# Rayleigh-quotient stage of the largest-eigenvalue estimate: S·v moved from one-column PE matmuls to a broadcast of v and DVE row reductions, with the lambda chain moved to the next pair

A Trainium2 kernel in raw Bass, reviewed for correctness before it was run.

## The reference

~~~python
import numpy as np
import jax
import jax.numpy as jnp
def _softmax(x, axis=-1):
    return jax.nn.softmax(x, axis=axis)
def _gelu(x):
    return jax.nn.gelu(x, approximate=True)
def _silu(x):
    return jax.nn.silu(x)
def _sigmoid(x):
    return jax.nn.sigmoid(x)
def _layernorm(x, axis=-1, eps=1e-05):
    m = jnp.mean(x, axis=axis, keepdims=True)
    v = jnp.var(x, axis=axis, keepdims=True)
    return (x - m) / jnp.sqrt(v + eps)
def _scatter_add(tgt, idx, src, axis=0):
    return tgt.at[idx].add(src)
def _segment_sum(src, seg, n):
    return jax.ops.segment_sum(src, seg, n)
kernel_name = 'mk_adj_preln_d2_adj_r2_7d0e90'
def setup_inputs(seed: int=0):
    np.random.seed(seed)
    _w = jnp.asarray
    def _rec_inputs():
        import jax
        import jax.numpy as jnp
        _gk = jax.random.key(seed)
        x = 7.22e-05 + 1 * jax.random.normal(jax.random.fold_in(_gk, 1), (16, 512, 128), jnp.float32)
        _a = jax.random.bernoulli(jax.random.fold_in(_gk, 2), 0.03125, (512, 512))
        _a = jnp.logical_or(_a, jnp.swapaxes(_a, -1, -2))
        _a = jnp.logical_or(_a, jnp.eye(512, dtype=bool))
        _af = _a.astype(jnp.float32)
        _af = _af * jax.random.uniform(jax.random.fold_in(_gk, 3), (512, 512), jnp.float32, 0.05, 0.000976562)
        adj = _af
        return (x, adj)
    x, adj = _rec_inputs()
    def _L0_gnn_setup():
        import jax, jax.numpy as jnp
        import numpy as np
        N_STEPS = 8
        SPATIAL_SCALE = 1.0
        key = jax.random.key(seed)
        ks = jax.random.split(key, 6)
        B, N, D = (32, 512, 128)
        x = jax.random.normal(ks[0], (B, N, D), dtype=jnp.float32)
        adj_mx = jax.random.uniform(ks[1], (N, N), dtype=jnp.float32) / N
        alpha_train = jnp.ones((N,), dtype=jnp.float32)
        w = jnp.eye(D, dtype=jnp.float32) + 0.01 * jax.random.normal(ks[2], (D, D), dtype=jnp.float32)
        d = jax.random.uniform(ks[3], (D,), dtype=jnp.float32)
        fc_in_w = jax.random.normal(ks[4], (D, D), dtype=jnp.float32) * (1.0 / np.sqrt(D))
        fc_in_b = jnp.zeros((D,), dtype=jnp.float32)
        return {'x': x, 'adj_mx': adj_mx, 'alpha_train': alpha_train, 'w': w, 'd': d, 'fc_in_w': fc_in_w, 'fc_in_b': fc_in_b, 'vt': 0}
    _L0_gnn_all = _L0_gnn_setup()
    _L0_gnn_in = {k: v for k, v in _L0_gnn_all.items() if k in ('alpha_train', 'w', 'd', 'fc_in_w', 'fc_in_b')}
    del _L0_gnn_all
    def _L1_gnn_setup():
        import jax, jax.numpy as jnp
        import numpy as np
        EPS_LN = 1e-05
        def _layernorm(x, g, b):
            mu = x.mean(-1, keepdims=True)
            var = ((x - mu) ** 2).mean(-1, keepdims=True)
            return (x - mu) / jnp.sqrt(var + EPS_LN) * g + b
        key = jax.random.key(seed)
        B, N, D, H = (4, 1024, 128, 4)
        hid = int(D * 2.0)
        ks = jax.random.split(key, 12)
        x = jax.random.normal(ks[0], (B, N, D), jnp.float32)
        Au = jax.random.uniform(ks[1], (N, N)) < 0.004
        A = jnp.logical_or(Au, Au.T)
        A = A.at[jnp.arange(N), jnp.arange(N)].set(False)
        Af = A.astype(jnp.float32)
        deg = Af.sum(axis=1)
        L = jnp.diag(deg) - Af
        adjacency = Af + jnp.eye(N, dtype=jnp.float32)
        s = lambda k, sh, f: jax.random.normal(k, sh, jnp.float32) * f
        sc = 1.0 / np.sqrt(D)
        Wc = s(ks[2], (D, D), sc)
        bc = jnp.zeros((D,), jnp.float32)
        Wq = s(ks[3], (D, D), sc)
        Wk = s(ks[4], (D, D), sc)
        Wv = s(ks[5], (D, D), sc)
        Wo = s(ks[6], (D, D), sc)
        bo = jnp.zeros((D,), jnp.float32)
        W1 = s(ks[7], (D, hid), sc)
        b1 = jnp.zeros((hid,), jnp.float32)
        W2 = s(ks[8], (hid, D), 1.0 / np.sqrt(hid))
        b2 = jnp.zeros((D,), jnp.float32)
        g1 = jnp.ones((D,), jnp.float32)
        be1 = jnp.zeros((D,), jnp.float32)
        g2 = jnp.ones((D,), jnp.float32)
        be2 = jnp.zeros((D,), jnp.float32)
        g3 = jnp.ones((D,), jnp.float32)
        be3 = jnp.zeros((D,), jnp.float32)
        return dict(x=x, L=L, adjacency=adjacency, Wc=Wc, bc=bc, g1=g1, be1=be1, Wq=Wq, Wk=Wk, Wv=Wv, Wo=Wo, bo=bo, g2=g2, be2=be2, W1=W1, b1=b1, W2=W2, b2=b2, g3=g3, be3=be3)
    _L1_gnn_all = _L1_gnn_setup()
    _L1_gnn_in = {k: v for k, v in _L1_gnn_all.items() if k in ('Wc', 'bc', 'g1', 'be1', 'Wq', 'Wk', 'Wv', 'Wo', 'bo', 'g2', 'be2', 'W1', 'b1', 'W2', 'b2', 'g3', 'be3')}
    del _L1_gnn_all
    return {'x': x, 'adj': adj, 'L0_gnn_alpha_train': _L0_gnn_in['alpha_train'], 'L0_gnn_w': _L0_gnn_in['w'], 'L0_gnn_d': _L0_gnn_in['d'], 'L0_gnn_fc_in_w': _L0_gnn_in['fc_in_w'], 'L0_gnn_fc_in_b': _L0_gnn_in['fc_in_b'], 'L1_gnn_Wc': _L1_gnn_in['Wc'], 'L1_gnn_bc': _L1_gnn_in['bc'], 'L1_gnn_g1': _L1_gnn_in['g1'], 'L1_gnn_be1': _L1_gnn_in['be1'], 'L1_gnn_Wq': _L1_gnn_in['Wq'], 'L1_gnn_Wk': _L1_gnn_in['Wk'], 'L1_gnn_Wv': _L1_gnn_in['Wv'], 'L1_gnn_Wo': _L1_gnn_in['Wo'], 'L1_gnn_bo': _L1_gnn_in['bo'], 'L1_gnn_g2': _L1_gnn_in['g2'], 'L1_gnn_be2': _L1_gnn_in['be2'], 'L1_gnn_W1': _L1_gnn_in['W1'], 'L1_gnn_b1': _L1_gnn_in['b1'], 'L1_gnn_W2': _L1_gnn_in['W2'], 'L1_gnn_b2': _L1_gnn_in['b2'], 'L1_gnn_g3': _L1_gnn_in['g3'], 'L1_gnn_be3': _L1_gnn_in['be3']}
def reference(x, adj, L0_gnn_alpha_train, L0_gnn_w, L0_gnn_d, L0_gnn_fc_in_w, L0_gnn_fc_in_b, L1_gnn_Wc, L1_gnn_bc, L1_gnn_g1, L1_gnn_be1, L1_gnn_Wq, L1_gnn_Wk, L1_gnn_Wv, L1_gnn_Wo, L1_gnn_bo, L1_gnn_g2, L1_gnn_be2, L1_gnn_W1, L1_gnn_b1, L1_gnn_W2, L1_gnn_b2, L1_gnn_g3, L1_gnn_be3):
    import jax
    import jax.numpy as jnp
    def _L0_gnn_ref(x, adj_mx, alpha_train, w, d, fc_in_w, fc_in_b, vt):
        import jax, jax.numpy as jnp
        import numpy as np
        N_STEPS = 8
        SPATIAL_SCALE = 1.0
        x0 = jax.lax.stop_gradient(x)
        h = jnp.einsum('bnd,ed->bne', x, fc_in_w) + fc_in_b
        alph = jax.nn.sigmoid(alpha_train)[:, None]
        d_clamped = jnp.clip(d, 0.0, 1.0)
        w_eff = w * d_clamped @ w.T
        dt = jnp.float32(SPATIAL_SCALE / N_STEPS)
        def euler_step(h, _):
            ax = jnp.einsum('nm,bmd->bnd', adj_mx, h)
            f = alph * 0.5 * (ax - h) + h @ w_eff - h + x0
            return (h + dt * f, None)
        h, _ = jax.lax.scan(euler_step, h, None, length=N_STEPS)
        return h
    def _L1_gnn_ref(x, L, adjacency, Wc, bc, g1, be1, Wq, Wk, Wv, Wo, bo, g2, be2, W1, b1, W2, b2, g3, be3):
        import jax, jax.numpy as jnp
        import numpy as np
        EPS_LN = 1e-05
        def _layernorm(x, g, b):
            mu = x.mean(-1, keepdims=True)
            var = ((x - mu) ** 2).mean(-1, keepdims=True)
            return (x - mu) / jnp.sqrt(var + EPS_LN) * g + b
        B, N, D = x.shape
        H = 4
        hd = D // H
        eig = jnp.linalg.eigvalsh(L)
        lam_max = eig[-1] + 1e-08
        L_norm = 2.0 * L / lam_max - jnp.eye(N, dtype=L.dtype)
        xp = jnp.einsum('mn,bnf->bmf', L_norm, x)
        h = xp @ Wc + bc
        h = _layernorm(h, g1, be1)
        h = jax.nn.relu(h)
        x1 = h + x
        q = (x1 @ Wq).reshape(B, N, H, hd).transpose(0, 2, 1, 3)
        k = (x1 @ Wk).reshape(B, N, H, hd).transpose(0, 2, 1, 3)
        v = (x1 @ Wv).reshape(B, N, H, hd).transpose(0, 2, 1, 3)
        scores = jnp.einsum('bhnd,bhmd->bhnm', q, k) / np.sqrt(hd).astype(np.float32)
        scores = jnp.where(adjacency[None, None] > 0, scores, jnp.float32(-1000000000.0))
        attn = jax.nn.softmax(scores, axis=-1)
        o = jnp.einsum('bhnm,bhmd->bhnd', attn, v)
        o = o.transpose(0, 2, 1, 3).reshape(B, N, D)
        o = o @ Wo + bo
        x2 = _layernorm(x1 + o, g2, be2)
        m = jax.nn.gelu(x2 @ W1 + b1, approximate=False) @ W2 + b2
        return _layernorm(x2 + m, g3, be3)
    h = jnp.maximum(_layernorm(x, axis=-1), 0.0)
    x = x + _L0_gnn_ref(h, adj, L0_gnn_alpha_train, L0_gnn_w, L0_gnn_d, L0_gnn_fc_in_w, L0_gnn_fc_in_b, 0)
    h = jnp.maximum(_layernorm(x, axis=-1), 0.0)
    x = x + _L1_gnn_ref(h, adj, adj, L1_gnn_Wc, L1_gnn_bc, L1_gnn_g1, L1_gnn_be1, L1_gnn_Wq, L1_gnn_Wk, L1_gnn_Wv, L1_gnn_Wo, L1_gnn_bo, L1_gnn_g2, L1_gnn_be2, L1_gnn_W1, L1_gnn_b1, L1_gnn_W2, L1_gnn_b2, L1_gnn_g3, L1_gnn_be3)
    return x
_drawn_inputs = setup_inputs
def setup_inputs(seed=0):
    import zlib
    import numpy as np
    out = dict(_drawn_inputs(seed))
    spreads = {'L0_gnn_alpha_train': (1.0, 0.6),
     'L0_gnn_fc_in_b': (0.0, 0.1),
     'L1_gnn_bc': (0.0, 0.1),
     'L1_gnn_g1': (1.0, 0.2),
     'L1_gnn_be1': (0.0, 0.1),
     'L1_gnn_bo': (0.0, 0.1),
     'L1_gnn_g2': (1.0, 0.2),
     'L1_gnn_be2': (0.0, 0.1),
     'L1_gnn_b1': (0.0, 0.318),
     'L1_gnn_b2': (0.0, 0.1),
     'L1_gnn_g3': (1.0, 0.2),
     'L1_gnn_be3': (0.0, 0.1)}
    factors = {}
    for name, (base, spread) in spreads.items():
        noise = np.random.default_rng([zlib.crc32(name.encode()), seed]).standard_normal(out[name].shape)
        drawn = base * np.exp(spread * noise) if base else spread * noise
        out[name] = jnp.asarray(drawn.astype(out[name].dtype))
    for name, factor in factors.items():
        out[name] = (out[name] * factor).astype(out[name].dtype)
    return out
~~~

## The kernel before

This version passed the check below.

Parts that the change does not touch are left out, as marked.

~~~python
from contextlib import ExitStack
from math import comb
import concourse.bass as bass
from concourse import mybir
F32 = mybir.dt.float32
F32R = mybir.dt.float32r
BF16 = mybir.dt.bfloat16
ALU = mybir.AluOpType
ACT = mybir.ActivationFunctionType
AX = mybir.AxisListType
BATCH, N, D = 16, 512, 128
P = 128
NT = N // P
STEPS = 8
DT = 1.0 / STEPS
HEADS = 4
HD = D // HEADS
HID = 2 * D
HT = HID // P
EPS = 1e-5
GROUP = 3
MASKED = 1e30
TINY = 1e-15
BC, G1, BE1, BO, G2, BE2, B2, G3, BE3 = range(9)
ROWS = 9
UNITS = NT * HEADS
# ... lines 27 to 29 left out
        return
    eng.wait_ge(semaphore, value)
def squaring_at(p, place):
    if not 0 <= p <= LAST_SQUARED or place not in SQUARES[p]:
        return None
    i = SQUARES[p].index(place)
    q = sum(len(rows) for rows in SQUARES[:p]) // NT + i // NT
    return q, q % 2, i % NT
def trace_at(p, place):
    if not 0 <= p <= LAST_SQUARED or place not in TRACES[p]:
        return None
    return sum(len(rows) for rows in SQUARES[:p]) // NT + TRACES[p].index(place)
def unrolled(body, last, first=0):
    for r in range(first, last):
        body(r, r % 2, r // 2)
def within(r, low, high):
    return low <= r <= high if isinstance(r, int) else True
PAIRS = BATCH // 2
ROW_PLACES = ("T1a", "T2a", "C0a", "C1a", "T1b", "T2b", "C0b", "C2b")
SQUARES = (ROW_PLACES,) * 5 + (ROW_PLACES[:NT],)
TRACES = (("T0a", "C3a"),) * 5 + (("T0a",),)
LAST_SQUARED = len(SQUARES) - 1
SQUARINGS = sum(len(rows) for rows in SQUARES) // NT
LAM_PAIR, KEY_PAIR = LAST_SQUARED + 1, LAST_SQUARED + 2
SHIFT = 0.45
SHIFTED = range(1, SQUARINGS - 4)
assert KEY_PAIR == PAIRS - 1 and 2.0 ** (SQUARINGS - len(SHIFTED)) * (2 / (1 - SHIFT)) ** len(SHIFTED) >= 2.0 ** 16
def scale_steps(q):
    return 6 + NT if q in SHIFTED else 3
def scales_until(q):
    return sum(scale_steps(i) for i in range(q))
class Shared:
    pass
def two_layers(nc, x, adj, alpha, w, d, fc_w, fc_b, Wc, bc, g1, be1, Wq, Wk, Wv, Wo, bo, g2, be2, W1, b1, W2, b2,
               g3, be3, out):
    x_dram = x.rearrange("b (t p) d -> p b t d", p=P)
    out_dram = out.rearrange("b (t p) d -> p b t d", p=P)
    with ExitStack() as whole:
        def tensor(ctx, name, shape, dt=F32):
            return ctx.enter_context(nc.sbuf_tensor(name, shape, dt))
        def sem(name):
            return whole.enter_context(nc.semaphore(name))
        psum = [whole.enter_context(nc.psum_tensor(f"bank{i}", [P, N], F32)) for i in range(8)]
        waited = (sem("dve_waited"), sem("pool_waited"))
        y = tensor(whole, "y", [P, BATCH * N])
        with ExitStack() as early:
            adjT = tensor(early, "adjT", [P, NT, N])
        L_lo = tensor(whole, "L_lo", [P, NT, N], F32R)
        mask = tensor(whole, "mask", [P, NT, N], BF16)
        ident = tensor(whole, "ident", [P, P])
        ones = tensor(whole, "ones", [P, P])
        exponent = tensor(whole, "exponent", [P, NT])
        two_over_lam = tensor(whole, "two_over_lam", [P, 1])
# ... lines 83 to 100 left out
        one.h = [tensor(whole, f"h{i}", [P, NT, D]) for i in range(2)]
        one.y, one.Lnorm, one.ident, one.exponent = y, adjT, ident, exponent
        one.dve_waited, one.pool_waited = waited
        one.L_lo = L_lo
        one.b_stats, one.b_mv = tensor(whole, "stats_b", [P, NT, 6]), tensor(whole, "mv_b", [P, NT, 2])
        one.b_var_eps, one.b_rstd = tensor(whole, "ve_b", [P, NT]), tensor(whole, "rstd_b", [P, NT])
        one.v = [tensor(whole, "v_0", [P, NT, D]), None]
        with ExitStack() as early:
            one.S = tensor(early, "S", [P, NT, N])
            one.Sq = [tensor(early, f"Sq{i}", [P, NT, N], F32R) for i in range(2)]
            one.B = tensor(early, "B", [P, GROUP, GROUP, D])
            one.powers = tensor(early, "powers", [P, STEPS + 1, D + 1])
            one.U_rows = tensor(early, "U_rows", [GROUP, N])
            one.w_in, one.fc_in, one.wT, one.dwT = (tensor(early, n, [P, D]) for n in ("w_in", "fc_in", "wT", "dwT"))
        one.q_parts, one.k_parts = (tensor(whole, n, [P, 2, N], F32R) for n in ("q_parts", "k_parts"))
        one.q_stack, one.k_stack = [None, None], [None, None]
        one.q_stack[0], one.k_stack[0] = (tensor(whole, f"{n}_stack0", [P, HEADS, N], F32R) for n in "qk")
        one.x1 = [tensor(whole, "x1_0", [P, NT, D]), None]
        one.x1T = tensor(whole, "x1T", [P, N])
        one.convT = tensor(whole, "convT", [P, N])
        one.z, one.z_std, one.z_gain, one.z_norm = (
            tensor(whole, n, [P, NT, D]) for n in ("z", "z_std", "z_gain", "z_norm"))
        one.bounce = [[nc.dram_tensor(f"bounce_{n}{i}", (2, P, N), F32, kind="Internal").ap() for i in range(2)]
# ... lines 124 to 145 left out
        layer0(nc, whole, tensor, sem, psum, x_dram, adj, alpha, w, d, fc_w, fc_b,
               (bc, g1, be1, bo, g2, be2, b2, g3, be3), (Wc, Wq, Wk, Wv, Wo), (W1, W2, b1), one,
               y, adjT, mask, ident, ones, exponent, two_over_lam, waited)
        layer1(nc, whole, tensor, sem, psum, one, out_dram, y, mask, ident, exponent, waited)
def inverse_root(pool, b, mv, mv_ready, var_eps, rstd, pool_step, used_sem, used, exponent, pool_waited):
    pool.wait_ge(mv_ready, b + 1)
    at_least(pool, pool_step, 2 * b)
    at_least(pool, used_sem, used)
    pool.sem_inc(pool_waited, 1)
    pool.tensor_scalar(var_eps[:, :], mv[:, :, 1], EPS, None, ALU.add).then_inc(pool_step, 1)
    pool.wait_ge(pool_step, 2 * b + 1)
    pool.tensor_tensor(out=rstd[:, :], in0=var_eps[:, :], in1=exponent[:, :], op=ALU.pow).then_inc(pool_step, 1)
# ... lines 158 to 184 left out
def conv_out(act, one, bank, b):
    act.wait_ge(one.conv_psum, b + 1)
    act.activation(one.convT[:, :], bank[:, :], ACT.Copy).then_inc(one.conv_ready, 1)
def conv_weights(pe, one, bank, b):
    pe.wait_ge(one.conv_ready, b + 1)
# ... lines 190 to 251 left out
def k_product(pe, one, bank, b):
    pe.wait_ge(one.x1T_ready, b + 1)
    pe.matmul(bank[:, :], one.Wks[:, :], one.x1T[:, :], start=True, stop=True).then_inc(one.k_psum, 1)
def q_product(pe, one, bank, b):
    pe.matmul(bank[:, :], one.Wqs[:, :], one.x1T[:, :], start=True, stop=True).then_inc(one.q_psum, 1)
def v_product(pe, one, bank, b):
    for t in range(NT):
# ... lines 259 to 296 left out
def layer0(nc, whole, tensor, sem, psum, x_dram, adj, alpha, w, d, fc_w, fc_b, rows, weights, mlp, one,
           y, adjT, mask, ident, ones, exponent, two_over_lam, waited):
    dve_waited, pool_waited = waited
    with ExitStack() as ctx:
# ... lines 301 to 313 left out
        W = powers[:, 1, 0:D]
        B = one.B
        B_parts = [sb(f"B_{part}", [P, GROUP, GROUP, D], F32R) for part in ("hi", "lo")]
        U = sb("U", [P, NT, GROUP])
# ... lines 318 to 411 left out
        SQ_BANK = psum[7]
# ... lines 413 to 421 left out
        with nc.Block() as block:
            @block.sync
            def _(sp):
# ... lines 425 to 427 left out
                def load_layer1_weights():
# ... lines 429 to 436 left out
                    sp.dma_start(one.b1s[:, :], b1.rearrange("(j p) -> p j", p=P),
                                 allow_slow_non_contiguous=True).then_inc(one.mlp_loaded, 16)
                def load_x(b, s, half):
                    at_least(sp, x0_ready, b - 1)
# ... lines 441 to 449 left out
            def _(pool):
                pool.memset(ident[:, :], 0.0).then_inc(consts_set, 1)
                pool.memset(ones[:, :], 1.0).then_inc(consts_set, 1)
                pool.memset(exponent[:, :], -0.5).then_inc(consts_set, 1)
                pool.memset(one.minus_one[:, :], -1.0).then_inc(consts_set, 1)
# ... lines 455 to 457 left out
                def scales(b, s):
                    pool.wait_ge(mv_ready, b + 1)
                    at_least(pool, x0_ready, b - 1)
                    pool.sem_inc(pool_waited, 1)
                    pool.tensor_scalar(var_eps[s][:, :], mv[s][:, :, 1], EPS, None, ALU.add).then_inc(ln_pool, 1)
                    pool.wait_ge(consts_set, 4)
                    pool.wait_ge(ln_pool, 4 * b + 1)
# ... lines 465 to 508 left out
            def _(pe):
# ... lines 510 to 522 left out
                def power(k):
                    pe.wait_ge(power_ready, k)
                    pe.matmul(psum[5][:, 0:D + 1], W, powers[:, k - 1, :], start=True,
                              stop=True).then_inc(power_psum, 1)
                def node_power(mt, parts, psum_sem):
                    for k in range(NT):
# ... lines 529 to 533 left out
                pe.wait_ge(small_loaded, 16 * 3)
                pe.transpose(psum[6][:, 0:NT + 2], small_rows[:, :], ident[0:NT + 2, 0:NT + 2]).then_inc(setup_psum, 1)
                pe.wait_ge(w_loaded, 16)
                pe.transpose(psum[4][:, 0:D], w_in[:, :], ident[:, :]).then_inc(setup_psum, 1)
                pe.wait_ge(wT_ready, 2)
                pe.matmul(psum[5][:, 0:D], wT[:, :], dwT[:, :], start=True, stop=True).then_inc(setup_psum, 1)
                pe.wait_ge(loaded, 16 * NT)
                for mt in range(NT):
# ... lines 542 to 557 left out
                pe.wait_ge(B_step, 1)
                pe.matmul(SQ_BANK[:, 0:1], ones[:, :], row_sum[:, :], start=True, stop=True).then_inc(setup_psum, 1)
                pe.wait_ge(PT_sum_ready, 1)
                pe.wait_ge(U_ready, 2)
# ... lines 562 to 569 left out
                for c in range(3):
# ... lines 571 to 573 left out
                    pe.matmul(psum[4 + c][:, 0:cols], ones[0:1, :], row_flat[:, c * N:c * N + cols], start=True,
                              stop=True).then_inc(one.rows_spread, 1)
                pe.wait_ge(PT_lo_ready, 2 * NT)
                for mt in range(NT):
                    node_power(mt, P2T_parts, P3_psum)
                def bias_rows():
# ... lines 580 to 584 left out
                    for i in range(GROUP):
                        last = pe.transpose(psum[2][0:GROUP, i * D:(i + 1) * D], beta[:, i * GROUP:(i + 1) * GROUP],
                                            ident[:, :])
                    last.then_inc(setup_psum, 1)
                def bias_part():
                    pe.wait_ge(rows_ready, 2)
                    for nt in range(NT):
                        pe.matmul(psum[nt][:, 0:GROUP * D], U_rows[:, nt * P:(nt + 1) * P], beta_rows[:, :],
                                  start=True, stop=True).then_inc(bias_psum, 1)
                pe.wait_ge(one.rows_copied, 3)
                def squarings(p, place):
                    squaring, q = squaring_at(p, place), trace_at(p, place)
                    if squaring:
                        square(*squaring)
                    if q is not None:
                        cols = 3 if q in SHIFTED else 1
                        pe.wait_ge(trace_part_ready, q + 1)
                        pe.matmul(SQ_BANK[:, 0:cols], ones[:, :], trace_part[:, 0:cols], start=True,
                                  stop=True).then_inc(trace_psum, 1)
                def square(q, s, mt):
                    if mt == 0:
                        pe.wait_ge(trace_step, scales_until(q) + (scale_steps(q) if q in SHIFTED else 1))
                    else:
                        pe.wait_ge(square_ready, NT * q + mt)
                    for k in range(NT):
                        last = pe.matmul(SQ_BANK[:, :], Sq[s][:, k, mt * P:(mt + 1) * P], Sq[s][:, k, :],
# ... lines 611 to 626 left out
                def x0_turned(b):
                    pe.wait_ge(x0_ready, b + 1)
                    at_least(pe, T_lo_ready[0], b)
                    for nt in range(NT):
                        last = pe.transpose(psum[4][:, nt * P:(nt + 1) * P], x0[:, nt, :], ident[:, :])
                    last.then_inc(T_psum[0], 1)
                def first_power(b):
                    pe.wait_ge(x0_lo_ready, b + 1)
                    at_least(pe, T_lo_ready[1], b)
                    node_product(psum[5], PT_parts).then_inc(T_psum[1], 1)
                def second_power(b):
                    at_least(pe, T_lo_ready[2], b)
                    node_product(psum[6], P2T_parts).then_inc(T_psum[2], 1)
                def feature_products(b, nt):
                    at_least(pe, C_ready, NT * b + nt - 1)
                    for m in range(GROUP):
                        if nt == 0:
                            pe.wait_ge(T_lo_ready[m], b + 1)
                        for n, (x, c) in enumerate(products(T_parts[m], B_parts)):
                            last = pe.matmul(psum[nt % 2][:, 0:GROUP * D], x[:, nt * P:(nt + 1) * P],
                                             c[:, m, :, :].rearrange("p i d -> p (i d)"),
                                             start=m == 0 and n == 0, stop=m == GROUP - 1 and n == 2)
                    last.then_inc(C_psum, 1)
                def early(p, place):
                    step = (p - LAM_PAIR, place)
                    if step == (-1, "T1b"):
                        pe.wait_ge(square_ready, NT * SQUARINGS)
                        for nt in range(NT):
                            for k in range(NT):
                                last = pe.matmul(SQ_BANK[:, nt:nt + 1], S[:, k, nt * P:(nt + 1) * P], v[:, k:k + 1],
                                                 start=k == 0, stop=k == NT - 1)
                        last.then_inc(lam_psum, 1)
                    if step == (-1, "C0b"):
                        pe.wait_ge(Sv_step, 3)
                        pe.matmul(SQ_BANK[:, NT:NT + 2], ones[:, :], quotient[:, :], start=True,
                                  stop=True).then_inc(lam_psum, 1)
                    if step == (0, "Y0_1"):
                        pe.wait_ge(one.weights_loaded, 16 * 5)
                        pe.wait_ge(lam_step, 6 + NT)
                        for k in range(NT):
                            conv(pe, one, SQ_BANK, 0, 0, k)
                    if step == (0, "C1a"):
                        conv_weights(pe, one, SQ_BANK, 0)
                    if step == (0, "T1b"):
                        pe.wait_ge(one.z_ready, 1)
                        for k in range(NT):
                            conv(pe, one, SQ_BANK, 1, 1, k)
                    if step == (0, "C0b"):
                        conv_weights(pe, one, SQ_BANK, 1)
                    if step == (1, "T1a"):
                        pe.wait_ge(one.z_ready, 2)
                        x1_transpose(pe, one, SQ_BANK, 0, 0)
                    if step == (1, "Y1_0"):
                        k_product(pe, one, SQ_BANK, 0)
                    if step == (1, "T2a"):
                        pe.wait_ge(one.k_lo_ready, 1)
                        q_product(pe, one, SQ_BANK, 0)
                    if step == (1, "Y0_1"):
                        pe.wait_ge(one.q_lo_ready, 1)
                        v_product(pe, one, SQ_BANK, 0)
                    if step == (2, "Y1"):
                        pe.wait_ge(one.v_copied, 1)
                        for k in range(NT // 2):
                            conv(pe, one, SQ_BANK, 2, 0, k)
                    if step == (2, "Y1_1"):
                        for k in range(NT // 2, NT):
                            conv(pe, one, SQ_BANK, 2, 0, k)
                def pair(p):
                    def then(place):
                        squarings(p, place)
                        early(p, place)
                    a, b = 2 * p, 2 * p + 1
                    enters, leaves = within(p, 0, PAIRS - 1), within(p, 1, PAIRS)
# ... lines 700 to 746 left out
            def _(act):
# ... lines 748 to 787 left out
                def square_out(p, place):
                    squaring = squaring_at(p, place)
                    if squaring:
# ... lines 791 to 794 left out
                        act.activation(Sq[1 - s][:, mt, :], SQ_BANK[:, :], ACT.Identity, scale=trace_inv2[:, 0:1],
                                       accum_out=v[:, mt:mt + 1]).then_inc(square_ready, 1)
                def C2_hi(b, s):
                    act.wait_ge(C_ready, NT * (b + 1))
# ... lines 799 to 864 left out
            def _(dve):
# ... lines 866 to 879 left out
                dve.wait_ge(dve_setup, 2)
                dve.tensor_scalar(d_dt[:, :], d_clip[:, :], DT, None, ALU.mult).then_inc(dve_setup, 1)
                dve.wait_ge(dve_setup, 3)
                dve.wait_ge(setup_psum, turned_w)
                dve.tensor_copy(wT[:, :], psum[4][:, 0:D]).then_inc(wT_ready, 1)
                dve.tensor_scalar(dwT[:, :], psum[4][:, 0:D], d_dt[:, 0:1], None, ALU.mult).then_inc(wT_ready, 1)
                dve.wait_ge(ident_ready, 1)
                dve.tensor_copy(powers[:, 0, 0:D], ident[:, :])
# ... lines 888 to 890 left out
                dve.wait_ge(alpha_exp, 1)
                dve.tensor_scalar(a_one[:, :], a_exp[:, :], 1.0, None, ALU.add).then_inc(dve_setup, 1)
                dve.wait_ge(dve_setup, 4)
                dve.reciprocal(a_sig[:, :], a_one[:, :]).then_inc(dve_setup, 1)
                dve.wait_ge(dve_setup, 5)
                dve.tensor_scalar(edge_scale[:, :], a_sig[:, :], 0.5 * DT, None, ALU.mult).then_inc(dve_setup, 1)
                dve.tensor_scalar(self_scale[:, :], a_sig[:, :], -0.5 * DT, 1.0 - DT, ALU.mult,
                                  ALU.add).then_inc(dve_setup, 1)
# ... lines 899 to 946 left out
                for j in range(STEPS + 1):
# ... lines 948 to 950 left out
                    dve.tensor_scalar(B[:, j % GROUP, j // GROUP, :], FW(k),
                                      float(comb(STEPS, j)), None, ALU.mult).then_inc(B_step, 1)
                turned_lo(1, P2T_parts, NT + 2)
                dve.tensor_scalar(S[:, :, :], S[:, :, :], 0.5, None, ALU.mult).then_inc(S0_ready, 1)
                dve.wait_ge(S0_ready, 1)
                dve.tensor_copy(Sq[0][:, :, :], S[:, :, :]).then_inc(S0_ready, 1)
# ... lines 957 to 963 left out
                for t in range(NT):
                    dve.scalar_tensor_tensor(out=Sq[0][:, t, t * P:(t + 1) * P], in0=ident[:, :],
                                             scalar=shift[:, 0:1], in1=S[:, t, t * P:(t + 1) * P],
                                             op0=ALU.mult, op1=ALU.add).then_inc(S0_ready, 1)
                dve.wait_ge(S0_ready, 3 + NT)
                dve.tensor_tensor_reduce(diagonal[:, :, :], diagonal_of(Sq[0]).bitcast(F32), ident_tiles, 1.0, 0.0,
                                         ALU.mult, ALU.add, trace_part[:, 0:1]).then_inc(trace_part_ready, 1)
                dve.wait_ge(setup_psum, second_U)
# ... lines 972 to 977 left out
                for i in range(STEPS):
                    for j in range(STEPS - i):
                        dve.wait_ge(B_step, at[j])
                        count += 1
                        at[j] = count
                        Bj = B[:, j % GROUP, j // GROUP, :]
                        dve.scalar_tensor_tensor(out=Bj, in0=powers[:, i, 0:D], scalar=DT * comb(i + j, j), in1=Bj,
# ... lines 985 to 1007 left out
                    dve.tensor_tensor(out=pair_parts[1][:, :, s, :], in0=C2[:, :, :],
                                      in1=pair_parts[0][:, :, s, :].bitcast(F32), op=ALU.subtract
                                      ).then_inc(C2_lo_ready, 1)
                def Y1_sum(p, half):
                    dve.wait_ge(Y1_psum, 2 * p - 1 + half)
                    own = C1[:, 2 * half:2 * half + 2, :, :].rearrange("p t s d -> p (t s d)")
                    dve.tensor_tensor(out=own, in0=psum[2 + half][:, :], in1=own, op=ALU.add).then_inc(Y1_ready, 1)
                def Y1_lo(p, half):
                    dve.wait_ge(Y1_hi_ready, 2 * p - 1 + half)
                    dve.tensor_tensor(out=pair_parts[1][:, 2 * half:2 * half + 2, :, :],
                                      in0=C1[:, 2 * half:2 * half + 2, :, :],
                                      in1=pair_parts[0][:, 2 * half:2 * half + 2, :, :].bitcast(F32),
                                      op=ALU.subtract).then_inc(Y1_lo_ready, 1)
                def y_out(p, half):
                    dve.wait_ge(Y0_psum, 2 * p - 1 + half)
                    own = y[:, bass.ds((2 * p - 2) * N, 2 * N)].rearrange("p (s t d) -> p s t d", s=2, t=NT)
                    own = own[:, :, 2 * half:2 * half + 2, :]
                    dve.tensor_tensor(out=own, in0=psum[2 + half][:, :].rearrange("p (t s d) -> p s t d", t=2, s=2),
                                      in1=own, op=ALU.add).then_inc(y_ready, 1)
                def early(p, at):
                    step = (p - LAM_PAIR, at)
                    if step == (0, "T1a"):
                        for b in range(2):
                            y_moments(dve, one, b)
                    if step == (-1, "Sv"):
                        dve.wait_ge(lam_psum, 1)
                        dve.tensor_copy(Sv[:, :], SQ_BANK[:, 0:NT]).then_inc(Sv_step, 1)
                        dve.wait_ge(Sv_step, 1)
                        dve.tensor_tensor_reduce(scratch4[:, :], v[:, :], Sv[:, :], 1.0, 0.0, ALU.mult, ALU.add,
                                                 quotient[:, 0:1]).then_inc(Sv_step, 1)
                        dve.wait_ge(Sv_step, 2)
                        dve.tensor_tensor_reduce(scratch4[:, :], v[:, :], v[:, :], 1.0, 0.0, ALU.mult, ALU.add,
                                                 quotient[:, 1:2]).then_inc(Sv_step, 1)
                    if step == (-1, "lam"):
                        dve.wait_ge(lam_psum, 2)
                        dve.tensor_scalar(quotient_all[:, :], SQ_BANK[:, NT:NT + 2], TINY, None,
                                          ALU.max).then_inc(lam_step, 1)
                        dve.wait_ge(lam_step, 1)
                        dve.reciprocal(den_inv[:, :], quotient_all[:, 1:2]).then_inc(lam_step, 1)
                        dve.wait_ge(lam_step, 2)
                        dve.tensor_scalar(lam[:, :], quotient_all[:, 0:1], den_inv[:, 0:1], 1e-8, ALU.mult,
                                          ALU.add).then_inc(lam_step, 1)
                        dve.wait_ge(lam_step, 3)
                        dve.reciprocal(lam_inv[:, :], lam[:, :]).then_inc(lam_step, 1)
                        dve.wait_ge(lam_step, 4)
                        dve.tensor_scalar(two_over_lam[:, :], lam_inv[:, :], 2.0, None, ALU.mult).then_inc(lam_step, 1)
                    if step == (0, "scale"):
                        dve.wait_ge(lam_step, 5)
                        dve.tensor_scalar(adjT[:, :, :], adjT[:, :, :], two_over_lam[:, 0:1], None,
                                          ALU.mult).then_inc(lam_step, 1)
                        dve.wait_ge(lam_step, 6)
                        for t in range(NT):
                            own = adjT[:, t, t * P:(t + 1) * P]
                            dve.tensor_tensor(out=own, in0=own, in1=ident[:, :], op=ALU.subtract).then_inc(lam_step, 1)
                    if step == (0, "z0"):
                        z_out(dve, one, SQ_BANK, 0)
                        z_moments(dve, one, 0)
                    if step == (0, "z0_std"):
                        z_standard(dve, one, 0)
                    if step == (0, "x1"):
                        residual(dve, one, 0, 0)
                    if step == (0, "z1"):
                        z_out(dve, one, SQ_BANK, 1)
                        z_moments(dve, one, 1)
                    if step == (1, "z1_std"):
                        z_standard(dve, one, 1)
                    if step == (1, "k"):
                        k_lo_out(dve, one, SQ_BANK, 0)
                    if step == (1, "q"):
                        q_lo_out(dve, one, SQ_BANK, 0)
                    if step == (1, "y2"):
                        y_moments(dve, one, 2)
                def trace_out(p, place):
                    q = trace_at(p, place)
                    if q is None:
                        return
                    done = scales_until(q)
                    dve.wait_ge(trace_psum, q + 1)
                    dve.tensor_scalar(trace[:, :], SQ_BANK[:, 0:1], TINY, None, ALU.max).then_inc(trace_step, 1)
                    dve.wait_ge(trace_step, done + 1)
                    at_least(dve, square_ready, NT * q)
                    if q in SHIFTED:
                        dve.scalar_tensor_tensor(out=mean_power[:, :], in0=trace[:, :], scalar=1.0 / N,
# ... lines 1091 to 1102 left out
                        for t in range(NT):
                            own = Sq[q % 2][:, t, t * P:(t + 1) * P]
                            dve.scalar_tensor_tensor(out=own, in0=ident[:, :], scalar=neg_shift[:, 0:1],
                                                     in1=own.bitcast(F32), op0=ALU.mult, op1=ALU.add
                                                     ).then_inc(trace_step, 1)
# ... lines 1108 to 1111 left out
                                          op=ALU.mult).then_inc(trace_step, 1)
                def trace_parts(p, place):
                    squaring = squaring_at(p, place)
                    if squaring and squaring[2] == NT - 1:
                        q, s, _ = squaring
                        if q == SQUARINGS - 1:
                            return
                        dve.wait_ge(square_ready, NT * (q + 1))
                        if q + 1 in SHIFTED:
                            dve.tensor_reduce(trace_part[:, 1:2], v[:, :], AX.X, ALU.add)
                            dve.tensor_tensor_reduce(scratch4[:, :], v[:, :], v[:, :], 1.0, 0.0, ALU.mult, ALU.add,
                                                     trace_part[:, 2:3])
                        dve.tensor_tensor_reduce(diagonal[:, :, :], diagonal_of(Sq[1 - s]).bitcast(F32), ident_tiles,
                                                 1.0, 0.0, ALU.mult, ALU.add, trace_part[:, 0:1]
                                                 ).then_inc(trace_part_ready, 1)
                def pair(p):
                    a, b = 2 * p, 2 * p + 1
                    enters, leaves = within(p, 0, PAIRS - 1), within(p, 1, PAIRS)
                    first = p == 0
                    trace_out(p, "T0a")
                    if leaves:
                        C2_lo(a - 1, 1)
                    if enters:
                        T_lo(0, a)
                    early(p, "z1_std")
                    if enters:
                        T_lo(1, a)
                    if first:
                        bias_rows_out()
                    if enters:
                        x_moments(b, 1, p)
                    early(p, "T1a")
                    if leaves:
                        Y1_sum(p, 0)
                        early(p, "k")
                        Y1_sum(p, 1)
                        Y1_lo(p, 0)
                        Y1_lo(p, 1)
                    trace_parts(p, "T2a")
                    early(p, "scale")
                    if enters:
                        T_lo(2, a)
                    early(p, "q")
                    if first:
                        bias_out()
                    if leaves:
                        y_out(p, 0)
                    trace_out(p, "Y0_0")
                    if enters:
                        x0_lo(b)
                    trace_parts(p, "Y0_0")
                    if leaves:
                        y_out(p, 1)
                    early(p, "y2")
                    if enters:
                        for nt in range(NT):
                            C_out(a, 0, nt)
                            trace_out(p, f"C{nt}a")
                            trace_parts(p, f"C{nt}a")
                            if nt == 2:
                                early(p, "z0")
                        C2_lo(a, 0)
                        T_lo(0, b)
                        early(p, "z0_std")
                        T_lo(1, b)
                        if within(p, 0, PAIRS - 2):
                            x_moments(a + 2, 0, p + 1)
                        trace_parts(p, "T2b")
                        early(p, "Sv")
                        T_lo(2, b)
                        early(p, "x1")
                        for nt in range(NT):
                            C_out(b, 1, nt)
                            trace_parts(p, f"C{nt}b")
                            if nt == 1:
                                if within(p, 0, PAIRS - 2):
                                    x0_lo(a + 2)
                                early(p, "lam")
                                early(p, "z1")
                def bias_rows_out():
                    dve.wait_ge(setup_psum, bias_turned)
                    dve.tensor_copy(U_rows[:, :], psum[1][0:GROUP, :]).then_inc(rows_ready, 1)
                    dve.tensor_copy(beta_rows[:, :], psum[2][0:GROUP, 0:GROUP * D]).then_inc(rows_ready, 1)
                def bias_out():
                    for nt in range(NT):
                        dve.wait_ge(bias_psum, nt + 1)
                        dve.tensor_copy(bias[:, nt, :, :].rearrange("p i d -> p (i d)"), psum[nt][:, 0:GROUP * D]
                                        ).then_inc(bias_ready, 1)
                x0_lo(0)
                for mt in range(NT):
                    turned_lo(mt, P3T_parts, 2 * NT + mt + 1)
                dve.wait_ge(B_hi_ready, 1)
                dve.tensor_tensor(out=B_parts[1][:, :, :, :], in0=B[:, :, :, :],
                                  in1=B_parts[0][:, :, :, :].bitcast(F32), op=ALU.subtract).then_inc(B_lo_ready, 1)
                for p in range(PAIRS + 1):
                    pair(p)
AT_X1, AT_X1T, AT_X1T_OUT, AT_K, AT_Q, AT_K_HI, AT_Q_HI, AT_K_LO, AT_Q_LO = 1, 2, 2, 3, 4, 3, 4, 4, 5
AT_V, AT_V_OUT = 14, 14
AT_CONV, AT_CONV_OUT, AT_Z, AT_Z_OUT, AT_Z_MOMENTS, AT_Z_STD = 6, 9, 10, 11, 12, 14
AT_Y_MOMENTS, AT_H = 9, (11, 12, 13)
AT_RINV, AT_SPREAD, AT_SPREAD_OUT, AT_O, AT_PROJ, AT_Z2 = 0, 3, 4, 8, 11, 12
AT_Z2_MOMENTS, AT_Z2_STD = 3, 5
TURN_LAG = 3
VALUES_LAG = 7
VALUES_STEP = 2
DVE_COPIES = (0, 7, 11, 13, 15)
AT_TRANSPOSE, AT_PRODUCTS = ((BATCH, 6), (BATCH, 9)), ((BATCH + 1, 2), (BATCH + 1, 5))
AT_W1_HI, AT_X2T_HI = (BATCH, 4), ((BATCH, 7), (BATCH, 10), (BATCH + 1, 3), (BATCH + 1, 6))
AT_HIDDEN = ((BATCH + 1, 2), (BATCH + 1, 5))
# ... lines 1221 to 1223 left out
AT_L_HI, AT_L_LO = (1, 1), (1, 2)
RING = 4
TURNED = 8
STACKS = 4
# ... lines 1228 to 1230 left out
def layer1(nc, whole, tensor, sem, psum, one, out_dram, y, mask, ident, exponent, waited):
# ... lines 1232 to 1364 left out
    def split_b2(dve):
        row = one.bc_all[0:2, B2:B2 + 1, :].broadcast_to([2, NT, D])
        dve.wait_ge(one.z_psum, BATCH)
        dve.tensor_scalar(ones_parts, ident[0:2, :], 0.0, 1.0, ALU.mult, ALU.add).then_inc(b2_step, 1)
        dve.tensor_copy(b2_hi[:, :, :], row).then_inc(b2_step, 1)
        dve.wait_ge(b2_step, 2)
        dve.tensor_tensor(out=b2_rest[0], in0=row, in1=b2_hi[:, :, :].bitcast(F32),
                          op=ALU.subtract).then_inc(b2_step, 1)
        dve.wait_ge(b2_step, 3)
        dve.tensor_scalar(b2_rest[1], b2_rest[0], ident[0:2, 1:2], None, ALU.mult).then_inc(b2_step, 1)
        dve.wait_ge(b2_step, 4)
        dve.scalar_tensor_tensor(out=b2_parts[:, :, :], in0=b2_hi[:, :, :].bitcast(F32), scalar=ident[0:2, 0:1],
                                 in1=b2_rest[1], op0=ALU.mult, op1=ALU.add).then_inc(b2_step, 1)
    with ExitStack() as ctx:
# ... lines 1379 to 1424 left out
        A_BANK, B_BANK = psum[4], psum[5]
        STACK_DMAS = 2 * STACKS * 16
# ... lines 1427 to 1435 left out
        with nc.Block() as block:
# ... lines 1437 to 1498 left out
            def _(pe):
                def scores(a, s, u, half):
# ... lines 1501 to 1504 left out
                    pe.matmul(psum[u % 2][:, :], q_stack[s][:, head, t * P:(t + 1) * P], k_stack[s][:, head, :],
                              start=True, stop=True).then_inc(scores_psum, 1)
                def turn(batch, u):
                    pe.wait_ge(exp_done, UNITS * batch + u + 1)
# ... lines 1509 to 1742 left out
_INS = ["x", "adj", "L0_gnn_alpha_train", "L0_gnn_w", "L0_gnn_d", "L0_gnn_fc_in_w", "L0_gnn_fc_in_b",
# ... lines 1744 to 1746 left out
def kernel(**inputs):
# ... lines 1748 to 1753 left out
    for name in _INS:
        a = _np.ascontiguousarray(inputs[name])
        arrays[f"in_{name}_dram"] = a
        args.append(nc.dram_tensor(f"in_{name}_dram", a.shape, _mybir.dt.from_np(a.dtype), kind="ExternalInput").ap())
    args.append(nc.dram_tensor("out_dram", (BATCH, N, D), _mybir.dt.float32, kind="ExternalOutput").ap())
# ... lines 1759 to 1761 left out
~~~

## The change

The change removes sixteen one-column fp32 matmuls that computed S·v on the PE. The DVE now builds diag(v) in `one.convT`, four matmuls against `ones` spread v along the free axis of `SQ_BANK` on every partition, and four `tensor_tensor_reduce` instructions multiply the rows of `S` by it and sum them. The reductions are spread over the places T2b, C0b and C1b of pair 5. The two-column sum over partitions moves to C3b, and the reciprocal chain for lambda moves to the start of pair 6, so neither engine waits long.

~~~diff
--- before.py
+++ after.py
@@ -50,8 +50,9 @@
 TRACES = (("T0a", "C3a"),) * 5 + (("T0a",),)
 LAST_SQUARED = len(SQUARES) - 1
 SQUARINGS = sum(len(rows) for rows in SQUARES) // NT
 LAM_PAIR, KEY_PAIR = LAST_SQUARED + 1, LAST_SQUARED + 2
+SV_PLACES = {"T2b": (0, 1), "C0b": (2,), "C1b": (3,)}
 SHIFT = 0.45
 SHIFTED = range(1, SQUARINGS - 4)
 assert KEY_PAIR == PAIRS - 1 and 2.0 ** (SQUARINGS - len(SHIFTED)) * (2 / (1 - SHIFT)) ** len(SHIFTED) >= 2.0 ** 16
 def scale_steps(q):
@@ -649,17 +650,16 @@
                     last.then_inc(C_psum, 1)
                 def early(p, place):
                     step = (p - LAM_PAIR, place)
                     if step == (-1, "T1b"):
-                        pe.wait_ge(square_ready, NT * SQUARINGS)
+                        pe.wait_ge(Sv_step, NT)
                         for nt in range(NT):
-                            for k in range(NT):
-                                last = pe.matmul(SQ_BANK[:, nt:nt + 1], S[:, k, nt * P:(nt + 1) * P], v[:, k:k + 1],
-                                                 start=k == 0, stop=k == NT - 1)
+                            last = pe.matmul(SQ_BANK[:, nt * P:(nt + 1) * P], ones[:, :],
+                                             one.convT[:, nt * P:(nt + 1) * P], start=True, stop=True)
                         last.then_inc(lam_psum, 1)
-                    if step == (-1, "C0b"):
-                        pe.wait_ge(Sv_step, 3)
-                        pe.matmul(SQ_BANK[:, NT:NT + 2], ones[:, :], quotient[:, :], start=True,
+                    if step == (-1, "C3b"):
+                        pe.wait_ge(Sv_step, 2 * NT + 2)
+                        pe.matmul(SQ_BANK[:, 0:2], ones[:, :], quotient[:, :], start=True,
                                   stop=True).then_inc(lam_psum, 1)
                     if step == (0, "Y0_1"):
                         pe.wait_ge(one.weights_loaded, 16 * 5)
                         pe.wait_ge(lam_step, 6 + NT)
@@ -1028,20 +1028,28 @@
                     step = (p - LAM_PAIR, at)
                     if step == (0, "T1a"):
                         for b in range(2):
                             y_moments(dve, one, b)
-                    if step == (-1, "Sv"):
-                        dve.wait_ge(lam_psum, 1)
-                        dve.tensor_copy(Sv[:, :], SQ_BANK[:, 0:NT]).then_inc(Sv_step, 1)
-                        dve.wait_ge(Sv_step, 1)
+                    if step == (-1, "v"):
+                        dve.wait_ge(square_ready, NT * SQUARINGS)
+                        for nt in range(NT):
+                            dve.tensor_scalar(one.convT[:, nt * P:(nt + 1) * P], ident[:, :], v[:, nt:nt + 1], None,
+                                              ALU.mult).then_inc(Sv_step, 1)
+                    if p == LAM_PAIR - 1 and at in SV_PLACES:
+                        for nt in SV_PLACES[at]:
+                            dve.wait_ge(lam_psum, 1)
+                            dve.tensor_tensor_reduce(diagonal[:, :, :].rearrange("p t d -> p (t d)"), S[:, nt, :],
+                                                     SQ_BANK[:, :], 1.0, 0.0, ALU.mult, ALU.add,
+                                                     Sv[:, nt:nt + 1]).then_inc(Sv_step, 1)
+                    if step == (-1, "C2b"):
+                        dve.wait_ge(Sv_step, 2 * NT)
                         dve.tensor_tensor_reduce(scratch4[:, :], v[:, :], Sv[:, :], 1.0, 0.0, ALU.mult, ALU.add,
                                                  quotient[:, 0:1]).then_inc(Sv_step, 1)
-                        dve.wait_ge(Sv_step, 2)
                         dve.tensor_tensor_reduce(scratch4[:, :], v[:, :], v[:, :], 1.0, 0.0, ALU.mult, ALU.add,
                                                  quotient[:, 1:2]).then_inc(Sv_step, 1)
-                    if step == (-1, "lam"):
+                    if step == (0, "lam"):
                         dve.wait_ge(lam_psum, 2)
-                        dve.tensor_scalar(quotient_all[:, :], SQ_BANK[:, NT:NT + 2], TINY, None,
+                        dve.tensor_scalar(quotient_all[:, :], SQ_BANK[:, 0:2], TINY, None,
                                           ALU.max).then_inc(lam_step, 1)
                         dve.wait_ge(lam_step, 1)
                         dve.reciprocal(den_inv[:, :], quotient_all[:, 1:2]).then_inc(lam_step, 1)
                         dve.wait_ge(lam_step, 2)
@@ -1132,8 +1140,9 @@
                     if leaves:
                         C2_lo(a - 1, 1)
                     if enters:
                         T_lo(0, a)
+                    early(p, "lam")
                     early(p, "z1_std")
                     if enters:
                         T_lo(1, a)
                     if first:
@@ -1169,25 +1178,26 @@
                             trace_out(p, f"C{nt}a")
                             trace_parts(p, f"C{nt}a")
                             if nt == 2:
                                 early(p, "z0")
+                        early(p, "v")
                         C2_lo(a, 0)
                         T_lo(0, b)
                         early(p, "z0_std")
                         T_lo(1, b)
                         if within(p, 0, PAIRS - 2):
                             x_moments(a + 2, 0, p + 1)
                         trace_parts(p, "T2b")
-                        early(p, "Sv")
                         T_lo(2, b)
                         early(p, "x1")
+                        early(p, "T2b")
                         for nt in range(NT):
                             C_out(b, 1, nt)
+                            early(p, f"C{nt}b")
                             trace_parts(p, f"C{nt}b")
                             if nt == 1:
                                 if within(p, 0, PAIRS - 2):
                                     x0_lo(a + 2)
-                                early(p, "lam")
                                 early(p, "z1")
                 def bias_rows_out():
                     dve.wait_ge(setup_psum, bias_turned)
                     dve.tensor_copy(U_rows[:, :], psum[1][0:GROUP, :]).then_inc(rows_ready, 1)
~~~

## The check

The check is the build for the chip, then a run in the instruction-level simulator with its race detector on. The run must end, and the outputs must be finite and agree with the reference within bounds. The ways it can end:

A. it passes
B. a data race: two accesses to the same memory (SBUF, PSUM or DRAM) that nothing orders, a PSUM bank conflict among them
C. a semaphore race: a wait that different increments can meet, or an increment or clear that is not ordered with a wait and can change what the wait sees
D. deadlock or hang: instructions wait on each other for ever, whether the build finds the cycle, the simulator stops, or the run times out
E. NaN or inf turns up in an output or on the way
F. wrong values: finite, but they differ from the reference by more than the check allows
G. a read of memory that was never written or still holds another tile's data, or an access out of bounds
H. the build refuses the kernel: no space, an operand or instruction that the hardware rules do not allow, or a check of the builder such as low-precision accumulation
I. the chip stops the program with an error

## The review, before the run

**Algebra.** Block nt of `convT` is `ident * v[:, nt]`. `ones` transposed times that block gives `SQ_BANK[p, nt*128+j] = v[j, nt]`, the same on every partition. `S[:, nt, :]` holds row nt*128+p, so the reduction yields (S·v)[nt*128+p] in `Sv[p, nt]`. This is the layout the old `tensor_copy` left, and `v` keeps the order that `accum_out=v[:, mt:mt+1]` gives it. Shapes agree at [128, 512], and `convT` is fully written before it is read.

**Semaphore counts.** SQUARINGS is 44/4 = 11, LAM_PAIR is 6, and offset -1 is pair 5.
- `Sv_step` rises 4 at "v", 2 at T2b, 1 at C0b, 1 at C1b and 2 at C2b, for a total of 10. The waits are 4 (PE, T1b), 8 (DVE, C2b) and 10 (PE, C3b).
- `lam_psum` is 1 after T1b and 2 after C3b, matching the waits. `lam_step` still ends at 6+NT.

**Deadlock.** DVE "v" sits after the four `C_out(a, 0, nt)` and before any T of batch b. It waits only for `square_ready` at 44, which PE itself used to await at T1b. PE T1b then waits for "v". DVE at T2b waits for the T1b matmuls, which need nothing later. PE at C3b needs DVE C2b, which follows `C_out(b, 1, 2)`; the products for that are issued before C3b. "lam" in pair 6 waits for C3b of pair 5. The PE call `then("C3b")` is not shown, but the DVE and the place tables use the `C{nt}a`/`C{nt}b` family throughout.

**SQ_BANK.** Pair 5 squares only at T1a, T2a, C0a and C1a, so nothing else claims the bank afterwards. ACT's last read precedes T1b through `square_ready`, then "v", then `Sv_step`. All four DVE reads finish before C3b writes columns 0:2, by the wait for 10. The next write is the conv at Y0_1, behind `lam_step` 6+NT. Four `start=True` matmuls on disjoint columns clear bits but keep data, as the Trainium skill's PSUM page states. The old column groups did the same. Each reduction has one PSUM input, which is allowed.

**convT memory.** It is allocated after the `early` stack closed, so it lies over early tensors. If slots are handed out in order, `q_parts` and `k_parts` (8192 B) cover `S`, and the two stacks cover `Sq`. `x1` and `x1T` cover the first 4096 B of `B`. `convT` then spans offsets 28672 to 30720, the last 512 B of `B` and the start of `powers`. Both are setup data and are dead by pair 5. `S` stays intact until k and q are written in pair 7. ACT's first `conv_out` write waits for `conv_psum`, which follows the PE reads of `convT`.

**Same-engine hazards, the least trusted place.** The reads of `Sv` have their wait (8). The four reductions all write the discard buffer `diagonal`, and nothing orders nt=0 before nt=1. The wait between the two `scratch4` writers is also gone; the old code had `dve.wait_ge(Sv_step, 2)` there. Neither buffer is read in this stage, and the DVE queue is strictly in order. The Trainium skill's VectorE page reports stale data for read-after-write, not for two writes. A detector that counts same-engine write-after-write would report this place. No such pair without a wait is visible in the passing version, so it cannot be fully closed from the text shown.

**Numerics.** Products and sums stay fp32. Multiplying by ones and adding zeros only copies v. The TINY clamp and the quotient are unchanged.

A 0.66, B 0.22, C 0.01, D 0.05, E 0.01, F 0.02, G 0.01, H 0.02, I 0.00

Forecast: A

## The result

The version failed with a data race.

~~~text
RaceCondition: Single-core race (core 0)
WRITE(diagonal) without proper synchronization with prior op WRITE(diagonal) which is DVE instruction #562, but this WRITE is only synchronized with DVE instructions through #556.
Prior Instruction I-4394 : DVE TENSOR_TENSOR_REDUCE wait:S[lam_psum]>=1 out=[dt.bfloat16@diagonal_set:[[512, 128], [1, 512]], dt.float32@Sv_set:[[4, 128], [1, 1]]] in=[dt.float32@S_set:[[2048, 128], [1, 512]], dt.float32@bank7_set:[[512, 128], [1, 512]], 0, 1] isa_opcode=174 verify=True op_name=TENSOR_TENSOR_REDUCE rd1_en=True subdim=0 shape=CustomDveShape.TTSS imm2=0.0 row=1 perf_max=0 stateful=False 
Current Instruction I-4396 : DVE TENSOR_TENSOR_REDUCE wait:S[lam_psum]>=1 out=[dt.bfloat16@diagonal_set:[[512, 128], [1, 512]], dt.float32@Sv_set+1:[[4, 128], [1, 1]]] in=[dt.float32@S_set+512:[[2048, 128], [1, 512]], dt.float32@bank7_set:[[512, 128], [1, 512]], 0, 1] isa_opcode=174 verify=True op_name=TENSOR_TENSOR_REDUCE rd1_en=True subdim=0 shape=CustomDveShape.TTSS imm2=0.0 row=1 perf_max=0 stateful=False 
~~~

## The repair

A later version passed the same check. Against the failing version:

~~~diff
--- before.py
+++ after.py
@@ -1029,27 +1029,29 @@
                     if step == (0, "T1a"):
                         for b in range(2):
                             y_moments(dve, one, b)
                     if step == (-1, "v"):
                         dve.wait_ge(square_ready, NT * SQUARINGS)
                         for nt in range(NT):
                             dve.tensor_scalar(one.convT[:, nt * P:(nt + 1) * P], ident[:, :], v[:, nt:nt + 1], None,
                                               ALU.mult).then_inc(Sv_step, 1)
                     if p == LAM_PAIR - 1 and at in SV_PLACES:
+                        dve.wait_ge(lam_psum, 1)
                         for nt in SV_PLACES[at]:
-                            dve.wait_ge(lam_psum, 1)
+                            dve.wait_ge(Sv_step, NT + nt)
                             dve.tensor_tensor_reduce(diagonal[:, :, :].rearrange("p t d -> p (t d)"), S[:, nt, :],
                                                      SQ_BANK[:, :], 1.0, 0.0, ALU.mult, ALU.add,
                                                      Sv[:, nt:nt + 1]).then_inc(Sv_step, 1)
                     if step == (-1, "C2b"):
                         dve.wait_ge(Sv_step, 2 * NT)
                         dve.tensor_tensor_reduce(scratch4[:, :], v[:, :], Sv[:, :], 1.0, 0.0, ALU.mult, ALU.add,
                                                  quotient[:, 0:1]).then_inc(Sv_step, 1)
+                        dve.wait_ge(Sv_step, 2 * NT + 1)
                         dve.tensor_tensor_reduce(scratch4[:, :], v[:, :], v[:, :], 1.0, 0.0, ALU.mult, ALU.add,
                                                  quotient[:, 1:2]).then_inc(Sv_step, 1)
                     if step == (0, "lam"):
                         dve.wait_ge(lam_psum, 2)
                         dve.tensor_scalar(quotient_all[:, :], SQ_BANK[:, 0:2], TINY, None,
                                           ALU.max).then_inc(lam_step, 1)
                         dve.wait_ge(lam_step, 1)
                         dve.reciprocal(den_inv[:, :], quotient_all[:, 1:2]).then_inc(lam_step, 1)
                         dve.wait_ge(lam_step, 2)
~~~

## Which parts matter

Each of these was run through the same check:

- only the part of the repair at lines 1038 to 1039 (from `for nt in SV_PLACES[at]:`) of the failing version: failed with a data race ("RaceCondition: Single-core race (core 0) / WRITE(scratch4) without proper synchronization with prior op WRITE(scratch4) which is DVE instruction #580, but this WRITE is only synchronized with DVE instructions through #575. / Prior Instruction I-4420 : DVE TENSOR_TENSOR_REDUCE wait:S[Sv_step]>=8 out=[dt.float32@scratch4_set:[[4, 128], [1, 4]], dt.float32@quotient_set:[[2, 128], [1, 1]]] in=[dt.float32@power_rows_set:[[4, 128], [1, 4]], dt.float32@Sv_set:[[4, 128], [1, 4]], 0, 1] isa_opcode=174 verify=True op_name=TENSOR_TENSOR_REDUCE rd1_en=True subdim=0 ")
- only the part of the repair at lines 1047 to 1047 (from `dve.tensor_tensor_reduce(scratch4[:, :], v[:, :], v[:, :], 1.0, 0.0, A`) of the failing version: failed with a data race, as before

## Why

**The fault.** At the places in `SV_PLACES`, each row reduction sends its elementwise product to the scratch tile `diagonal` and its sum to `Sv[:, nt:nt + 1]`. All four trips write the whole of `diagonal`. The only wait that the loop puts before each is

`dve.wait_ge(lam_psum, 1)`

PE raises that semaphore to 1 on the last of the four spreading matmuls, and not again until "C3b". At "T1b", PE had waited for `Sv_step` to reach NT, which is 4, and the four "v" instructions supply that count. The wait therefore tells DVE about DVE work that preceded the spread of v. It says nothing about an earlier reduction.

The place "T2b" holds trips 0 and 1. In the message the prior instruction writes `Sv_set` from `S_set`, and the current one writes `Sv_set+1` from `S_set+512`. These are nt = 0 and nt = 1. Trip 0 raises `Sv_step` from 4 to 5 when it completes, but trip 1 does not wait for 5. It carries only `wait:S[lam_psum]>=1`, which is already met. The detector does not take DVE program order alone as proof that the earlier write is complete when the later one issues, so it finds two writes of `diagonal` that nothing orders. The trip's known DVE progress ends at #556, and the prior writer is #562.

**The second pair.** At "C2b" the two reductions into `quotient` both write `scratch4`. The change removed the line between them, `dve.wait_ge(Sv_step, 2)`, and put nothing in its place.

**The repair.** `dve.wait_ge(Sv_step, NT + nt)` makes trips 0 to 3 wait for 4, 5, 6 and 7. The "v" instructions already supply the 4. Each later value is reached only when the preceding reduction completes, so each write of `diagonal` follows the one before.

`dve.wait_ge(Sv_step, 2 * NT + 1)` waits for 9, which only the first `scratch4` writer can supply after the count of 8.

The part runs decide that both are needed. With only the loop part, the check moves on to a race on `scratch4`, whose prior writer has `wait:S[Sv_step]>=8` and writes the first column of `quotient`. With only the `scratch4` wait, the check fails with a data race as before.

These waits are a cure in the detector's sense, since each, apart from trip 0's wait for 4, names the completion of the prior writer. The increments already existed and the totals stay at 4, 8 and 10, so no wait on PE changes. Moving `dve.wait_ge(lam_psum, 1)` out of the loop adds no ordering against the prior reduction; its value is the same on every trip. Leaving it inside beside the new wait was not run.

**Not settled.** The first run stops at trips 0 and 1. Whether trips 2 and 3 would have been reported, given the `C_out` calls that lie between them and whose bodies are left out, was not run. The exact instruction behind #556 is not shown either.

## On a chip

Harm on a chip is not shown and looks unlikely. In the printed code `diagonal` and `scratch4` appear only as discarded outputs, and the sums go to separate columns of `Sv` and `quotient`, so the order of the scratch writes would not alter lambda. The Trainium skill's VectorE page measures stale data for a same-engine read after a write without a semaphore and gives no measurement for two writes, and some lines that could read these tiles are left out.

## The review in hindsight

The review named both pairs, `diagonal` and `scratch4`, and called them the least trusted place, yet it gave B 0.22 and forecast A. It noted the missing waits correctly and then weighed them by what a chip would do: "Neither buffer is read in this stage, and the DVE queue is strictly in order." The check was a race detector, so what had to be asked was whether that detector accepts engine order between two DVE writes.

The step that went wrong was the small weight given to "No such pair without a wait is visible in the passing version, so it cannot be fully closed from the text shown." The absence was evidence for B.

The old code went further. Its two reductions at "Sv" read `v` and `Sv` and wrote different columns of `quotient`. The only bytes that the second shared with a write of the first were those of `scratch4`. The line `dve.wait_ge(Sv_step, 2)` therefore served just one visible purpose between them, to order two discarded writes. Its deletion, together with a new loop that writes one scratch tile with only a PE semaphore before it, pointed to B before any run.

The semaphore counts, the bank ownership and the algebra agree with the repaired version, which keeps them and passes.

## What to carry to other kernels

When a reduction has a discarded elementwise output, treat that scratch tile as a real write: this detector reported two DVE writes of one tile that no wait ordered, although one engine issued both in program order. In a loop that reuses such a tile, check that each trip has a wait that cannot be met before the preceding trip completes, or an explicit drain; a producer's semaphore from another engine, already met, orders nothing between trips. Before deleting a same-engine wait, list every operand the two instructions share, scratch outputs included. After one race is found, look for its siblings, since the run stops at the first.
